# A change to a kernel

A Trainium2 kernel in raw Bass for eight cores. Each change is traced through the code before it is run; then its result is given, and at the end why.

## The inputs

From the reference program:

~~~python
kernel_name = 'mk_hybrid_d1_jaxref_r4_8e6346'
~~~

The reference program's inputs, by name, type and shape, before any split over the cores:

~~~text
L0_attn_a_x: float32 [16, 512, 256]
L0_attn_a_time_maa_x: float32 [1, 1, 256]
L0_attn_a_time_maa_w: float32 [1, 1, 256]
L0_attn_a_time_maa_k: float32 [1, 1, 256]
L0_attn_a_time_maa_v: float32 [1, 1, 256]
L0_attn_a_time_maa_r: float32 [1, 1, 256]
L0_attn_a_maa_w1: float32 [256, 128]
L0_attn_a_maa_w2: float32 [4, 32, 256]
L0_attn_a_decay_w1: float32 [256, 64]
L0_attn_a_decay_w2: float32 [64, 256]
L0_attn_a_time_decay: float32 [1, 1, 256]
L0_attn_a_time_faaaa: float32 [1, 16, 1, 1, 16]
L0_attn_a_Wr: float32 [256, 256]
L0_attn_a_Wk: float32 [256, 256]
L0_attn_a_Wv: float32 [256, 256]
L0_attn_a_Wo: float32 [256, 256]
L0_attn_a_ln_g: float32 [256]
L0_attn_a_ln_b: float32 [256]
L0_attn_b_Wq: float32 [256, 256]
L0_attn_b_Wk: float32 [256, 256]
L0_attn_b_Wv: float32 [256, 256]
L0_attn_b_Wb: float32 [256, 8]
L0_attn_b_ln_w: float32 [256]
L0_attn_b_ln_b: float32 [256]
L0_ffn_router_weight: float32 [16, 256]
L0_ffn_e_bias: float32 [16]
L0_ffn_gate_w: float32 [16, 128, 256]
L0_ffn_up_w: float32 [16, 128, 256]
L0_ffn_down_w: float32 [16, 256, 128]
L0_ffn_sh_gate_w: float32 [256, 256]
L0_ffn_sh_up_w: float32 [256, 256]
L0_ffn_sh_down_w: float32 [256, 256]
~~~

## The kernel

This version passes the check below. Parts that the changes do not touch are left out, as marked.

~~~python
import concourse.bass as bass
from concourse import mybir
from contextlib import ExitStack
CORES, ROWS, T, C = 8, 2, 512, 256
P = 128
NT = T // P
NH = C // P
E, EH = 16, 128
NS = 2
NE = NS + E
SLOTS = 4
RH, RN, RQ = 16, 16, 64
DH, DN, DQ = 8, 32, 32
DB = DQ // 2
DG = T // DQ
EPS = 1e-5
BIG = 1e9
FULL = 2.0 ** 15
XS = FULL / C ** 0.5
ROUTE = 2.5
# ... lines 21 to 27 stand in the diff
    squares.1 use.0.1 decay_rates.0 mix.0.2 norms_sum.1 rates_first.0 use.0.2 norms_root norms_turn norms_max
    factors scale.0.0 decays.0 mix.0.3 scale.0.1 high.0.0 high.0.1 scale.1.0 use.0.3*7 mix_in.1 prep.0
    spread_first.0 decayed_first.0 products.0 scale.1.1 args.0.0 low.0.0.0 low.0.0.1 mix_first.1 scores.0.0
    spread_next.0.0 mix.1.0 intra.0.0*1 low.0.1.0 inter.0.0 norm_y.0.0 args.0.1 low.0.1.1 scores.0.1 turn_y.0.0
    use.1.0 spread_next.0.1 project_y.0.0*2 mix.1.1 high.1.0 high.1.1 low.1.0.0 low.1.0.1 intra.0.1*1
# ... lines 33 to 113 left out
class Ring:
    def __init__(self, sem, tag, banks, names):
        self.banks, self.turn = banks, {name: n for n, name in enumerate(names)}
        self.filled = sem(f"{tag}_filled")
        self.emptied = [sem(f"{tag}{i}_emptied") for i in range(3)]
# ... lines 119 to 125 left out
    def wait_fill(self, eng, name):
        eng.wait_ge(self.filled, self.turn[name] + 1)
        return self.bank(name)
    def empty(self, name):
        return self.emptied[self.turn[name] % 3]
    def wait_empty(self, eng, upto=None):
        last = len(self.turn) if upto is None else self.turn[upto] + 1
# ... lines 133 to 136 left out
def hybrid_layers(nc, x, maa, maa_w1, maa_w2, decay_w1, decay_w2, time_decay, u_col, w_rkvo, ln_a,
# ... lines 138 to 143 left out
    with ctx:
        def sb(name, shape, dt=f32, stack=ctx):
            return stack.enter_context(nc.sbuf_tensor(name, shape, dt))
# ... lines 147 to 154 left out
        def columns(table, widths):
            at, views = 0, {}
# ... lines 157 to 160 left out
        K32, K16 = columns(CC32, CONST32), columns(CC16, CONST16)
        ident, identb = K32["ident"], K16["identb"]
        X, N = ([sb(f"{n}{row}", [P, NT, C]) for row in range(ROWS)] for n in ("X", "N"))
# ... lines 164 to 167 left out
        banks = [ctx.enter_context(nc.psum_tensor(f"bank{i}", [P, 512], f32)) for i in range(8)]
# ... lines 169 to 182 left out
        class Sems:
# ... lines 184 to 189 left out
            def group(self, tag, names):
                return {n: self(f"{tag}_{n}") for n in names.split()}
# ... lines 192 to 196 left out
        class Norms:
            def __init__(self, sem, names):
                self.turn = {name: n + 1 for n, name in enumerate(names)}
                self.var, self.rstd = sem("norm_var"), sem("norm_rstd")
                self.done = [sem(f"normed{row}") for row in range(ROWS)]
# ... lines 202 to 210 left out
            def root(self, pool, row, tiles, name):
                a, b = tiles
                pool.wait_ge(self.var, self.turn[name])
                pool.tensor_tensor(ve[row][:, a:b, 1], ve[row][:, a:b, 0], K32["nhalf"][:, 0:b - a], ALU.pow)\
                    .then_inc(self.rstd, 1)
            def standardise(self, dve, row, tiles, name):
                a, b = tiles
                dve.wait_ge(self.rstd, self.turn[name])
# ... lines 219 to 222 left out
        class Ffn:
# ... lines 224 to 226 left out
            def __init__(self, sem, stack, tag, runs, big, first_waits=(), before_route={}, early={}, silu=False):
                self.runs, self.first_waits, self.before_route = runs, first_waits, before_route
                self.s = sem.group("ffn", " ".join(self.PER_RUN))
# ... lines 230 to 261 left out
            def pe_route(self, pe, k):
                self.wait(pe, "xt", k, 2)
# ... lines 264 to 325 left out
            def act_turn(self, act, k):
                self.wait(act, "tr", k, 1)
                for a, bank in enumerate(self.turned[k]):
                    act.activation(self.x32[k][:, a, :], bank[:, :], ACT.Copy, scale=XS).then_inc(self.s["xt"], 1)
                    act.activation(self.xt[k][:, 0, a, :], bank[:, :], ACT.Copy, scale=XS).then_inc(self.s["xh"], 1)
            def act_route(self, act, k):
                self.wait(act, "lg", k, 1)
                act.activation(self.sc[:, :], CBK[:, 0:NT * E], ACT.Tanh, scale=0.5 / XS).then_inc(self.s["th"], 1)
            def act_parts(self, act, k):
                self.wait(act, "ct", k, 1)
                act.copy(self.by_expert[k], CBK[0:E, :]).then_inc(self.s["cs"], 1)
# ... lines 337 to 451 left out
        with ExitStack() as stack:
            sem = Sems(stack)
            def t(name, shape, dt=f32):
                return sb(name, shape, dt, stack)
# ... lines 456 to 486 left out
            S = t("s", [P, 2, NH, P])
# ... lines 488 to 490 left out
            d_chain, p_zero, d_weights = sem("dve_chain"), sem("pool_cleared"), sem("decay_weights")
# ... lines 492 to 514 left out
            def early(row):
                return second if row == 1 else first
# ... lines 517 to 527 left out
            with nc.Block() as block:
# ... lines 529 to 552 left out
                def _(pe):
# ... lines 554 to 628 left out
                    def decays(row):
# ... lines 630 to 634 left out
                        for i in range(NT):
                            for a in range(NH):
                                rates = WX[row][:, i * C + a * P:i * C + a * P + P]
                                at = 128 + a * 8 + 2 * i
# ... lines 639 to 654 left out
                    def scores(row, i):
# ... lines 656 to 658 left out
                        for a in range(NH):
                            b = late.take(pe, ("score", row, i, a))
                            for c in range(2):
                                at = i * P + c * RQ
# ... lines 663 to 665 left out
                    def carried(row, i, c):
                        b, at = late.bank(("y", row, i)), i * P + c * RQ
# ... lines 668 to 672 left out
                    def intra(row, i):
# ... lines 674 to 691 left out
                        for h in range(RH):
                            for c in range(2):
                                rows = slice(c * RQ, c * RQ + RQ)
# ... lines 695 to 713 left out
                    stages = dict(norms_sum=norms_sum, norms_turn=norms_turn, norms_max=norms_max, down_turn=down_turn,
# ... lines 715 to 721 left out
                def _(act):
# ... lines 723 to 787 left out
                    def prep(row):
                        for a in range(NH):
# ... lines 790 to 794 left out
                            act.sem_inc(late.empty(("kT", row, a)), 1)
                    def args(row, i):
                        for n in range(2):
# ... lines 798 to 804 left out
                            act.sem_inc(late.empty(("arg", row, i, n)), 1)
# ... lines 806 to 820 left out
                    def turn_y(row, i):
# ... lines 822 to 826 left out
                        act.sem_inc(late.empty(("yT", row, i)), 1)
                    stages = dict(squares=squares, high=high, down_square=down_square, down_parts=down_parts,
# ... lines 829 to 833 left out
                def _(dve):
                    link = linker(dve, d_chain)
                    def squares(m):
                        dve.wait_ge(w["sq"], NH * (m + 1))
# ... lines 838 to 842 left out
                    def norms_turn():
                        dve.wait_ge(w["pow"], 1)
                        dve.tensor_tensor(NM[:, :], N2[:, :], RN_[:, :], ALU.mult).then_inc(w["turn"], 1)
                        dve.wait_ge(w["turn"], 1)
                        dve.tensor_tensor(NN[:, 0:NE], NM[:, 0:NE], NM[:, NE:], ALU.mult)
                        link(dve.tensor_tensor(RR[:, 0:NE], RN_[:, 0:NE], RN_[:, NE:], ALU.mult))
                    def norms_max():
                        dve.wait_ge(w["norm"], 3)
                        link(dve.tensor_reduce(MX[:, :], YA[0:2 * NE, P:2 * P], AX.X, ALU.max))
                        dve.tensor_copy(MB[:, :], MX[:, :].to_broadcast([2 * NE, P])).then_inc(w["max"], 1)
# ... lines 853 to 867 left out
                    def down_norms(n):
                        half = slice(NE // 2 * n, NE // 2 * (n + 1))
                        dve.wait_ge(w_in[2], 16)
                        dve.tensor_tensor(D32[:, half, :], D32[:, half, :],
                                          NN[:, half].unsqueeze(2).to_broadcast([P, NE // 2, C]), ALU.mult).then_inc(w["dn"], 1)
# ... lines 873 to 875 left out
                    def down_turn():
                        dve.wait_ge(w["most"], NH)
                        dve.tensor_reduce(DM[:, :], DM2[:, :], AX.X, ALU.max).then_inc(w["turn"], 1)
                    def down_max():
# ... lines 880 to 882 left out
                        dve.tensor_copy(DXB[:, :], DX[0:1, :].to_broadcast([1, P])).then_inc(w["max"], 1)
# ... lines 884 to 907 left out
                            last = dve.tensor_scalar(UB[:, a, :], K32["same16"][:, :], UC[:, a:a + 1], None, ALU.mult)
# ... lines 909 to 913 left out
                    def mix_in(row):
# ... lines 915 to 917 left out
                        dve.wait_ge(R[row]["xt"], 2)
                        dve.tensor_tensor(XX[:, :, :], XT[:, :, 0:T], XT[:, :, 1:T + 1], ALU.subtract).then_inc(R[row]["xx"], 1)
# ... lines 920 to 925 left out
                    def mix(row, f):
# ... lines 927 to 929 left out
                        for a in range(NH):
# ... lines 931 to 934 left out
                            dve.sem_inc(ring.empty(("mix", row, f, a)), 1)
                        xf = XF[:, f % 2, :, :]
                        dve.tensor_tensor(xf, xf, XT[:, :, 1:T + 1], ALU.add).then_inc(R[row]["mixed"], 1)
                    def decay_rates(row):
                        dve.wait_ge(R[row]["we"], 1)
                        dve.tensor_copy(WX[row].rearrange("p (h n) -> p h n", n=RN),
                                        WE[row][:, :].unsqueeze(2).to_broadcast([P, NT * RH, RN])).then_inc(R[row]["wx"], 1)
                    def prep(row):
# ... lines 943 to 945 left out
                        dve.sem_inc(R[row]["s"], 1)
                    def scores(row, i):
                        for n in range(2):
# ... lines 949 to 953 left out
                            dve.sem_inc(late.empty(("score", row, i, n)), 1)
                    def intra(row, i):
                        b = late.wait_fill(dve, ("diag", row, i))
                        link(dve.tensor_tensor(DV[:, :], b[:, 0:C], VV[row][:, i, :], ALU.mult))
                        dve.sem_inc(late.empty(("diag", row, i)), 1)
                        b = late.wait_fill(dve, ("kv", row, i))
                        dve.wait_ge(R[row]["ws"], 1)
                        for c in range(2):
# ... lines 962 to 964 left out
                            if c == 1:
                                dve.sem_inc(late.empty(("kv", row, i)), 1)
# ... lines 967 to 977 left out
                    def inter(row, i):
# ... lines 979 to 984 left out
                        dve.sem_inc(late.empty(("y", row, i)), 1)
# ... lines 986 to 998 left out
                    def project_y(row, i):
                        b = late.wait_fill(dve, ("o", row, i))
                        link(dve.tensor_tensor(X[row][:, i, :], X[row][:, i, :], b[:, 0:C], ALU.add))
                        dve.sem_inc(late.empty(("o", row, i)), 1)
# ... lines 1003 to 1005 left out
                    stages = dict(squares=squares, norms_root=norms_root, norms_turn=norms_turn, norms_max=norms_max,
# ... lines 1007 to 1013 left out
                def _(pool):
# ... lines 1015 to 1026 left out
                    def down_root():
                        pool.wait_ge(w["root"], 2)
                        pool.tensor_tensor(DR[:, :], DSQ[:, :], K32["nhalf"][:, 0:1], ALU.pow).then_inc(w["dpow"], 1)
                    def norm_x(row):
                        norms.root(pool, row, (0, NT), ("x", row))
                    def rates(row, i):
                        for n in range(2):
# ... lines 1034 to 1037 left out
                            pool.tensor_tensor(
                                WM[:, n, :].rearrange("p (h q) -> p h q", q=RQ),
                                WE[row][:, i * RH + 8 * n:i * RH + 8 * n + 8].unsqueeze(2).to_broadcast([P, 8, RQ]),
                                K32["earlier"][:, :].unsqueeze(1).to_broadcast([P, 8, RQ]), ALU.mult).then_inc(R[row]["wm"], 1)
                    def spread(row, i):
# ... lines 1043 to 1046 left out
                        pool.tensor_tensor(
                            RX[:, 0, :, :], RT[row][:, 0, i * P:i * P + P].unsqueeze(1).to_broadcast([P, 8, P]),
                            K32["heads8"][:, :].unsqueeze(2).to_broadcast([P, 8, P]), ALU.mult).then_inc(R[row]["rx0"], 1)
                    def decayed(row, i):
# ... lines 1051 to 1057 left out
                        for c in range(2):
                            rows = slice(c * RQ, c * RQ + RQ)
# ... lines 1060 to 1088 left out
                        pool.tensor_tensor(yve[:, i, 1:2], yve[:, i, 0:1], K32["nhalf"][:, 0:1], ALU.pow)\
# ... lines 1090 to 1101 left out
                    stages = dict(norms_root=norms_root, low=low, down_root=down_root, norm_x=norm_x,
                                  rates_first=rates_first, spread_first=spread_first, decayed_first=decayed_first,
                                  products=products, scores=scores, spread_next=spread_next, inter=inter, turn_y=turn_y, project_y=project_y)
                    follow(ORDER_1, ffn.on_gpsimd(pool), stages)
            sem.end()
        with ExitStack() as stack:
            sem = Sems(stack)
            def t(name, shape, dt=f32):
                return sb(name, shape, dt, stack)
            WKV, WQB = t("WKV", [P, NH, 2 * C]), t("WQB", [P, NH, C + DH])
            LNB = t("LNB", [P, 2, C])
# ... lines 1113 to 1119 stand in the diff
            MAT, INV = t("problems", [P, DQ, DQ]), t("inverses", [P, DQ, DQ])
            TMP = Q[:, :, :].rearrange("p t c -> p (t c)")
            TMP_IN = TMP[:, 0:2 * DB * DB].rearrange("p (b i j) -> p b i j", b=2, i=DB)
# ... lines 1123 to 1136 stand in the diff
            def fills(step):
                name, n = step[0], step[1:]
                return {"project_in": [("x", *n, 0), ("x", *n, 1)], "project": [("kv", *n), ("qb", *n)],
                        "turn": [("t1", *n), ("t2", *n)], "pairs": [("ap", *n)],
                        "apply": [("wk", *n), ("wv", *n)]}.get(name, [])
            def fills_of(on_second):
                return [name for s in ORDER_2 for name in fills(s) if on_second_ring(s) == on_second]
            def on_second_ring(step):
                return step[1] == 1 and step[0] != "apply"
            first, second = Ring(sem, "ring", banks[5:], fills_of(False)), Ring(sem, "ffn_ring", banks[:3], fills_of(True))
            KS, OB, SP = banks[5:]
            def early(row):
                return second if row == 1 else first
            def ring_of(step):
                return second if on_second_ring(step) else first
            late = first
            ffn = Ffn(sem, stack, "fb", [(1, None, True), (0, (norms.done[0], 1 + NT), True), (1, (norms.done[1], 1 + NT), True)],
                      big=(t("fb_x32", [P, NH, T])[:, :, :], t("fb_xt", [P, 2, NH, T], f16)[:, :, :, :],
                           t("fb_hp", [P, 2, 2, 512], f16)[:, :, :, :], t("fb_th", [P, 512])[:, :], t("fb_h", [P, 512])[:, :],
                           [t(f"fb_spread{n}", [P, T])[:, :] for n in range(SLOTS)]),
# ... lines 1157 to 1163 stand in the diff
                    for dst, src in ((WKV[:, :, :], w_delta_kv.rearrange("(a p) n -> p a n", p=P)),
                                     (WQB[:, :, :], w_delta_qb.rearrange("(a p) n -> p a n", p=P)),
                                     (LNB[:, :, :], ln_b.unsqueeze(0).to_broadcast([P, 2, C]))):
                        sp.dma_start(dst, src).then_inc(ld_delta, 16)
                    sp.dma_start(INV[:, :, :].rearrange("p a b -> p (a b)"), lane_eye).then_inc(ld_eye, 16)
                    def pairs(row, i):
                        a_v = a_dram[row].rearrange("(c t h) i j -> t c i h j", t=NT, c=4)
                        halves = (D[row]["st0"], D[row]["st1"])
                        sp.wait_ge(D[row]["a"], i + 1)
                        for c in range(4):
                            sp.dma_start(a_v[i, c], AS[32 * c:32 * c + 32, i % 2, :].rearrange("p (h j) -> p h j", h=DH))\
                              .then_inc(halves[i % 2], 16)
                        if i == NT - 1:
                            for half in halves:
                                sp.wait_ge(half, 8 * 16)
                            sp.dma_start(MAT[:, :, :], a_dram[row]).then_inc(D[row]["mat"], 16)
                    def cross(row, part, step):
# ... lines 1181 to 1183 left out
                        sp.wait_ge(D[row]["inv"], DB - 1 + 8)
                        sp.dma_start(t_dram[row], INV[:, :, :]).then_inc(D[row]["tst"], 16)
                        sp.wait_ge(D[row]["tst"], 16)
# ... lines 1187 to 1196 left out
                    sp.wait_ge(stored, 2 * ROWS * 16)
                @block.tensor
                def _(pe):
                    def project_in(row):
# ... lines 1201 to 1208 left out
                    def project(row, i):
                        pe.wait_ge(ld_delta, 3 * 16)
                        pe.wait_ge(D[row]["xt"], 2)
# ... lines 1212 to 1220 left out
                    def turn(row, i):
                        pe.wait_ge(D[row]["kh"], i + 1)
                        b = early(row).take(pe, ("t1", row, i))
                        for a in range(NH):
                            pe.transpose(b[:, a * P:a * P + P], Q[:, i, a * P:a * P + P], ident[:, :])
                            last = pe.transpose(b[:, C + a * P:C + a * P + P], KH[row][:, i, a * P:a * P + P], ident[:, :])
                        last.then_inc(early(row).filled, 1)
                        b = early(row).take(pe, ("t2", row, i))
                        pe.wait_ge(D[row]["kb"], i + 1)
                        for a in range(NH):
                            last = pe.transpose(b[:, a * P:a * P + P], KB[:, i, a * P:a * P + P], ident[:, :])
                        last.then_inc(early(row).filled, 1)
# ... lines 1233 to 1246 stand in the diff
                            pe.wait_ge(D[row]["tld"], 4 * 16)
                            pe.wait_ge(D[row]["vbb"], NT)
                            if row == 1:
                                pe.wait_ge(D[0]["os"], NT)
                                pe.wait_ge(D[0]["vs"], DG)
                                pe.wait_ge(D[0]["s"], DG)
                        for name, xs in (("wk", KB), ("wv", VB)):
                            b = late.take(pe, (name, row, n))
                            for j in range(2):
                                for h in range(DH):
                                    at = j * C + (h // 4) * P
                                    last = pe.matmul(b[32 * (h % 4):32 * (h % 4) + 32, at:at + P],
                                                     xs[:, 2 * n + j, 32 * h:32 * h + 32], TB[:, 2 * n + j, h, :],
                                                     start=True, stop=True)
                            last.then_inc(late.filled, 1)
                    def solved_values(row, i):
# ... lines 1263 to 1269 stand in the diff
                        if g == 0:
                            late.wait_empty(pe, ("wv", row, 1))
                            pe.wait_ge(D[row]["wk"], NT)
                            pe.wait_ge(D[row]["wv"], NT)
# ... lines 1274 to 1313 stand in the diff
                           before=lambda step: keep_clock(pe, step, IDLE_2, fills, ring_of, ffn))
                @block.scalar
                def _(act):
                    def project_in(row):
                        for a in range(NH):
                            b = early(row).wait_fill(act, ("x", row, a))
                            act.copy(XT[:, a, :], b[:, :]).then_inc(D[row]["xt"], 1)
                            act.wait_ge(D[row]["xt"], a + 1)
                            act.sem_inc(early(row).empty(("x", row, a)), 1)
                    def project(row, i):
                        b = early(row).wait_fill(act, ("kv", row, i))
                        if i >= 1:
                            act.wait_ge(D[row]["ss"], i)
                        act.activation(SQ[:, :], b[:, 0:C], ACT.Square).then_inc(D[row]["sq"], 1)
                        if i >= 2:
                            act.wait_ge(D[row]["vbb"], i - 1)
                        act.copy(KH[row][:, i, :], b[:, 0:C]).then_inc(D[row]["kc"], 1)
# ... lines 1331 to 1333 left out
                        act.copy(Q[:, i, :], b[:, 0:C]).then_inc(D[row]["qk"], 1)
                        act.wait_ge(D[row]["qk"], i + 1)
                        act.sem_inc(early(row).empty(("qb", row, i)), 1)
                    def turn(row, i):
                        b = early(row).wait_fill(act, ("t1", row, i))
                        toks = slice(i * P, i * P + P)
                        act.copy(QT[row][:, :, toks], b[:, 0:C].rearrange("p (a n) -> p a n", a=NH)).then_inc(D[row]["turn"], 1)
                        act.copy(KHT[row][:, :, toks], b[:, C:2 * C].rearrange("p (a n) -> p a n", a=NH)).then_inc(D[row]["turn"], 1)
                        if i == 0:
                            act.wait_ge(D[row]["zero"], 1)
                        else:
                            early(row).wait_fill(act, ("ap", row, i - 1))
                        for h in range(4):
                            rows = slice(DN * h, DN * h + DN)
                            act.copy(KX[rows, :, h, :], b[rows, C:2 * C].rearrange("p (a n) -> p a n", a=NH))\
                               .then_inc(D[row]["kx"], 1)
                        act.wait_ge(D[row]["turn"], 3 * i + 2)
                        act.wait_ge(D[row]["kx"], 4 * i + 4)
                        act.sem_inc(early(row).empty(("t1", row, i)), 1)
                        b = early(row).wait_fill(act, ("t2", row, i))
                        act.copy(KBT[row][:, :, toks], b[:, 0:C].rearrange("p (a n) -> p a n", a=NH)).then_inc(D[row]["turn"], 1)
                        act.wait_ge(D[row]["turn"], 3 * i + 3)
                        act.sem_inc(early(row).empty(("t2", row, i)), 1)
                    def pairs(row, i):
                        b = early(row).wait_fill(act, ("ap", row, i))
# ... lines 1359 to 1364 stand in the diff
                            toks = slice((2 * n + j) * P, (2 * n + j) * P + P)
                            act.activation(KBT[row][:, :, toks], b[:, j * C:j * C + C].rearrange("p (a n) -> p a n", a=NH),
                                           ACT.Copy, scale=-1.0).then_inc(D[row]["wk"], 1)
                        act.wait_ge(D[row]["wk"], 2 * n + 2)
                        act.sem_inc(late.empty(("wk", row, n)), 1)
# ... lines 1370 to 1379 stand in the diff
                            act.copy(O[row][:, g // 4, :], OB[:, 0:C]).then_inc(D[row]["os"], 1)
                    stages = dict(project_in=project_in, project=project, turn=turn, pairs=pairs, apply=apply,
                                  key_state=key_state, update=update)
                    follow(ORDER_2, ffn.on_scalar(act), stages)
                @block.vector
                def _(dve):
                    link = linker(dve, d_chain)
                    def norm_x2(row):
# ... lines 1388 to 1391 left out
                    def project(row, i):
                        b = early(row).wait_fill(dve, ("kv", row, i))
                        dve.wait_ge(D[row]["sq"], i + 1)
                        link(dve.tensor_reduce(SS[:, i, 0, :], SQ[:, :].rearrange("p (h n) -> p h n", n=DN), AX.X, ALU.add))
                        dve.tensor_scalar(SS[:, i, 0, :], SS[:, i, 0, :], 1e-24, None, ALU.max).then_inc(D[row]["ss"], 1)
                        dve.wait_ge(D[row]["qk"], i + 1)
                        sg = SG[:, i % 2, :]
                        link(dve.tensor_scalar(sg, sg, 0.5, 0.5, ALU.mult, ALU.add))
                        dve.tensor_tensor(VB[:, i, :], b[:, C:2 * C], SG[:, i % 2, 0:C], ALU.mult).then_inc(D[row]["vb"], 1)
                        dve.wait_ge(D[row]["vb"], i + 1)
                        dve.sem_inc(early(row).empty(("kv", row, i)), 1)
                        dve.wait_ge(D[row]["kc"], i + 1)
                        dve.wait_ge(D[row]["rn"], i + 1)
# ... lines 1405 to 1418 stand in the diff
                            dve.wait_ge(D[row]["mat"], 16)
                        if step == 0 and r > 1:
                            dve.wait_ge(D[row]["inv"], r - 1)
                        elif step == 1:
                            dve.wait_ge(D[row]["mul"], r)
                        for b in range(2):
                            at, tmp = slice(DB * b, DB * b + r), TMP_IN[:, b, 0:r, 0:r]
                            if step == 0:
                                last = dve.tensor_tensor(tmp, INV[:, at, at],
                                                         MAT[:, DB * b + r, at].unsqueeze(1).to_broadcast([P, r, r]), ALU.mult)
                            else:
                                last = dve.tensor_reduce(INV[:, at, DB * b + r], tmp, AX.X, ALU.add, negate=True)
                        last.then_inc(D[row][("mul", "inv")[step]], 1)
                    def cross(row, part, step):
                        n = DB + part
                        if step == 0:
                            dve.wait_ge(D[row]["inv"], n - 1)
                        else:
                            dve.wait_ge(D[row]["mul"], n)
                        q = 4 * (part % 4)
                        if part < 4:
                            tmp = TMP_BY_K[:, :, :, q:DB]
                            if step == 0:
                                shape = [P, 4, DB, DB - q]
# ... lines 1443 to 1446 left out
                        else:
                            tmp = TMP_BY_R[:, :, :, 0:q + 4]
                            if step == 0:
                                shape = [P, DB, 4, q + 4]
                                t22 = INV[:, DB:DB + q + 4, DB + q:DB + q + 4].rearrange("p k r -> p r k")
                                last = dve.tensor_tensor(tmp, CROSS[:, :, 0:q + 4].unsqueeze(2).to_broadcast(shape),
                                                         t22.unsqueeze(1).to_broadcast(shape), ALU.mult)
                            else:
                                last = dve.tensor_reduce(INV[:, 0:DB, DB + q:DB + q + 4], tmp, AX.X, ALU.add, negate=True)
                        last.then_inc(D[row][("mul", "inv")[step]], 1)
                    def apply(row, n):
# ... lines 1458 to 1475 stand in the diff
                        o = O[row][:, i, :]
                        if part == 0:
                            dve.wait_ge(D[row]["os"], i + 1)
                            link(dve.bn_stats(ostats[:, i, :], o))
                            link(dve.bn_aggr(omv[:, i, :], ostats[:, i, :]))
                            dve.tensor_scalar(ove[:, i, 0:1], omv[:, i, 1:2], EPS, None, ALU.add).then_inc(D[row]["ov"], 1)
                        elif part == 1:
                            dve.wait_ge(ld_delta, 3 * 16)
                            dve.wait_ge(D[row]["orr"], i + 1)
                            link(dve.tensor_scalar(o, o, omv[:, i, 0:1], ove[:, i, 1:2], ALU.subtract, ALU.mult))
                            link(dve.tensor_tensor(o, o, LNB[:, 0, :], ALU.mult))
                        elif part == 2:
                            link(dve.tensor_tensor(o, o, LNB[:, 1, :], ALU.add))
                            link(dve.tensor_tensor(X[row][:, i, :], o, X[row][:, i, :], ALU.add))
                        elif part == 3:
# ... lines 1491 to 1497 stand in the diff
                def _(pool):
                    def norm_x2(row):
                        norms.root(pool, row, (0, NT), ("x", row))
                    def project_in(row):
                        if row == 1:
                            late.wait_fill(pool, ("wv", 0, 1))
                        pool.memset(KX, 0.0).then_inc(D[row]["zero"], 1)
                    def project(row, i):
                        pool.wait_ge(D[row]["ss"], i + 1)
                        pool.tensor_tensor(SS[:, i, 1, :], SS[:, i, 0, :], K32["nhalf"][:, 0:DH], ALU.pow).then_inc(D[row]["rn"], 1)
                        beta = SG[:, i % 2, C:C + DH].unsqueeze(2).to_broadcast([P, DH, DN])
                        pool.wait_ge(D[row]["kh"], i + 1)
                        pool.tensor_tensor(KB[:, i, :].rearrange("p (h n) -> p h n", n=DN),
                                           KH[row][:, i, :].rearrange("p (h n) -> p h n", n=DN), beta, ALU.mult)\
                            .then_inc(D[row]["kb"], 1)
# ... lines 1513 to 1528 stand in the diff
                            pool.memset(tile_of[r - 1], 0.0).then_inc(D[row]["tz"], 1)
                    def finish(row, i, part):
                        if part == 0:
                            pool.wait_ge(D[row]["ov"], i + 1)
                            pool.tensor_tensor(ove[:, i, 1:2], ove[:, i, 0:1], K32["nhalf"][:, 0:1], ALU.pow)\
# ... lines 1534 to 1541 stand in the diff
    import numpy as np
    p = np.arange(P)
    chunk, q = p // RQ, p % RQ
    same = chunk[:, None] == chunk[None, :]
    eye = np.eye(P)
    mats = {
        "ident": eye,
        "before": -(same & (p[:, None] < p[None, :])).astype(np.float32),
        "after": -(same & (p[:, None] > p[None, :])).astype(np.float32),
        "earlier": q[:, None] < np.arange(RQ)[None, :],
        "chunks": -(chunk[:, None] == np.arange(2)[None, :]).astype(np.float32),
# ... lines 1553 to 1560 stand in the diff
    forbid = np.where(np.arange(RQ)[None, :] <= q[:, None], -BIG, 0.0)
    b16 = mybir.dt.np(mybir.dt.bfloat16)
    group_low = np.tile((np.arange(4)[None, :] < np.arange(4)[:, None]).reshape(1, -1), (P, 1))
    expert_low = np.tile((np.arange(E)[None, :] < np.arange(E)[:, None]).reshape(1, -1), (P, 1))
    c16 = np.concatenate([eye, np.tile(forbid, (1, 8)), group_low, expert_low], 1).astype(b16)
    lane_eye = np.tile(np.eye(DQ, dtype=np.float32).reshape(1, -1), (P, 1))
    return np.ascontiguousarray(c32), np.ascontiguousarray(c16), lane_eye
def kernel(**inputs):
    import numpy as np
# ... lines 1570 to 1607 left out
~~~

## The check

Each version is built for the chip and then run in the instruction-level simulator with its race detector on. The run must end, and the outputs must be finite and agree with the reference within bounds. A version can fail by a data race, a semaphore race, a deadlock, NaN or inf, wrong values, a read of memory that it has not written, or a refusal by the build. The simulator fills memory that was never written with NaN and refuses most reads of bytes that still belong to an earlier tile.

## Change 1, to the kernel above

~~~diff
--- before.py
+++ after.py
@@ -21,7 +21,7 @@
 HS = FULL / (C * ROUTE)
 TINY = 1e-30
 CONST32 = {"ident": 128, "before": 128, "after": 128, "earlier": RQ, "chunks": 2, "heads8": 8,
-           "same16": 128, "same32": 128, "heads4": 4, "causal": DQ, "nhalf": 32}
+           "same16": 128, "same32": 128, "causal": 128, "nhalf": 32}
 CONST16 = {"identb": 128, "forbid": 512, "group_low": 16, "expert_low": 256}
 SCHEDULE_1 = """
     norm_x.0 decay_weights mix_in.0*16 mix_first.0*13 mix.0.0 squares.0 use.0.0*7 mix.0.1 norms_sum.0 norm_x.1
@@ -1113,7 +1113,7 @@
             TB = t("solved", [P, NT, DH, P])
             tile_of = [TB[:, i, :, :].rearrange("p h n -> p (h n)") for i in range(NT)]
             XT = tile_of[0].rearrange("p (a n) -> p a n", a=NH)
-            KX, QX = (tile_of[i].rearrange("p (a h n) -> p a h n", a=NH, h=4) for i in (1, 3))
+            KX = tile_of[1].rearrange("p (a h n) -> p a h n", a=NH, h=4)
             Q, KB, VB = t("q", [P, NT, C]), t("kb", [P, NT, C]), t("vb", [P, NT, C])
             SQ, SG, SS = t("sq", [P, C]), t("sg", [P, 2, C + DH]), t("ss", [P, NT, 2, DH])
             AS = t("as", [P, 2, C])
@@ -1123,14 +1123,14 @@
             TMP_BY_K = TMP.rearrange("p (i k j) -> p i k j", i=4, k=DB)
             TMP_BY_R = TMP.rearrange("p (i r k) -> p i r k", i=DB, r=4)
             CROSS = SQ[:, :].rearrange("p (i k) -> p i k", i=DB)
-            VP, S = t("vp", [P, 4, C]), t("d_s", [P, NH, P])
-            KH, KHT, KBT, QT, PT = ([t(f"{n}{row}", shape) for row in range(ROWS)] for n, shape in (
-                ("kh", [P, NT, C]), ("khT", [P, NH, T]), ("kbT", [P, NH, T]), ("qT", [P, NH, T]), ("pT", [P, NT, DH, DQ])))
-            UT, O = KHT, N
+            VP, S, PT, UT = t("vp", [P, 2, C]), t("d_s", [P, 2, NH, P]), t("pT", [P, 2, DH, P]), t("uT", [P, NH, T])
+            KH, KHT, KBT, QT = ([t(f"{n}{row}", shape) for row in range(ROWS)] for n, shape in (
+                ("kh", [P, NT, C]), ("khT", [P, NH, T]), ("kbT", [P, NH, T]), ("qT", [P, NH, T])))
+            O = N
             ostats, omv, ove = (t(n, [P, NT, k]) for n, k in (("ost", 6), ("omv", 2), ("ove", 2)))
-            d_chain, vp_zero = sem("dve_chain"), sem("values_cleared")
+            d_chain = sem("dve_chain")
             ld_delta, ld_eye, stored = sem("delta_loaded"), sem("eye_loaded"), sem("outputs_stored")
-            D = [sem.group(f"d{row}", "zero kx xt vb kb vbb ov orr kc qk sq ss rn kh pt turn exp a st0 st1 mat inv tst mul "
+            D = [sem.group(f"d{row}", "zero kx xt vb kb vbb ov orr kc qk sq ss rn kh ptf pt turn a st0 st1 mat inv tst mul "
                                       "tz tld wv wk ks vs up s o os") for row in range(ROWS)]
             norms = Norms(sem, [("x", s[1]) if s[0] == "norm_x2" else ("y", s[1], s[2]) for s in ORDER_2
                                 if s[0] == "norm_x2" or (s[0] == "finish" and s[3] == 3)])
@@ -1157,7 +1157,7 @@
                       before_route={1: lambda pe: second.wait_empty(pe)}, silu=True,
                       early={2: (KBT[0][:, :, :], QT[0][:, :, :].rearrange("p a t -> p (a t)").bitcast(f16)
                                  .rearrange("p (s a t) -> p s a t", s=2, a=NH),
-                                 PT[0][0:E, :, :, :].rearrange("p t h q -> p (t h q)")[:, 0:T], (banks[5], banks[7]))})
+                                 KHT[0][0:E, 0, :], (banks[5], banks[7]))})
             with nc.Block() as block:
                 @block.sync
                 def _(sp):
@@ -1233,14 +1233,12 @@
                     def pairs(row, i):
                         pe.wait_ge(D[row]["turn"], 3 * i + 3)
                         pe.wait_ge(D[row]["kx"], 4 * i + 4)
-                        pe.wait_ge(D[row]["exp"], i + 1)
                         b = early(row).take(pe, ("ap", row, i))
-                        for at, left, right in ((0, KBT[row], KX), (C, KHT[row], QX)):
-                            for a in range(NH):
-                                for c in range(4):
-                                    rows, toks = slice(32 * c, 32 * c + 32), slice(i * P + 32 * c, i * P + 32 * c + 32)
-                                    last = pe.matmul(b[rows, at + a * P:at + a * P + P], left[:, a, toks], right[:, a, :, rows],
-                                                     start=True, stop=True)
+                        for a in range(NH):
+                            for c in range(4):
+                                rows, toks = slice(32 * c, 32 * c + 32), slice(i * P + 32 * c, i * P + 32 * c + 32)
+                                last = pe.matmul(b[rows, a * P:a * P + P], KBT[row][:, a, toks], KX[:, a, :, rows],
+                                                 start=True, stop=True)
                         last.then_inc(early(row).filled, 1)
                     def apply(row, n):
                         if n == 0:
@@ -1263,7 +1261,7 @@
                         if i >= 1:
                             pe.wait_ge(D[row]["vs"], 4 * i)
                         for a in range(NH):
-                            pe.matmul(KS[:, a * P:a * P + P], UT[row][:, a, i * P:i * P + P], ident[:, :],
+                            pe.matmul(KS[:, a * P:a * P + P], UT[:, a, i * P:i * P + P], ident[:, :],
                                       start=a == 0, stop=False)
                     def key_state(row, g):
                         rows, toks = slice(32 * (g % 4), 32 * (g % 4) + 32), slice(g * 32, g * 32 + 32)
@@ -1274,40 +1272,45 @@
                             solved_values(row, 0)
                         pe.wait_ge(D[row]["s"], g + 1)
                         for a in range(NH):
-                            last = pe.matmul(KS[rows, a * P:a * P + P], KBT[row][:, a, toks], S[:, a, :],
+                            last = pe.matmul(KS[rows, a * P:a * P + P], KBT[row][:, a, toks], S[:, min(g % 4, 1), a, :],
                                              start=False, stop=a == NH - 1)
                         last.then_inc(D[row]["ks"], 1)
-                    def outputs(g):
-                        return OB[32 * (g % 4):32 * (g % 4) + 32, 0:C]
                     def query(row, g):
                         i, c = g // 4, g % 4
-                        if c > 0:
-                            values(row, g - 1)
-                        elif i > 0:
-                            pe.wait_ge(D[row]["os"], i)
-                        for a in range(NH):
-                            pe.matmul(outputs(g)[:, a * P:a * P + P], QT[row][:, a, g * 32:g * 32 + 32], S[:, a, :],
-                                      start=a == 0, stop=False)
-                    def values(row, g):
-                        i, c = g // 4, g % 4
+                        toks = slice(i * P, i * P + P)
+                        if c < NH:
+                            if c == 0 and i > 0:
+                                pe.wait_ge(D[row]["os"], i)
+                            elif c == 1:
+                                pe.wait_ge(D[row]["pt"], NH * i + 1)
+                            for h in range(4):
+                                rows = slice(DN * h, DN * h + DN)
+                                last = pe.matmul(OB[:, h * P:h * P + P], KHT[row][rows, c, toks], QT[row][rows, c, toks],
+                                                 start=True, stop=True, tile_position=(DN * h, 0))
+                            last.then_inc(D[row]["ptf"], 1)
+                        elif c == 3:
+                            pe.wait_ge(D[row]["pt"], NH * i + NH)
+                            for a in range(NH):
+                                pe.matmul(OB[:, a * P:a * P + P], QT[row][:, a, toks], S[:, 0, a, :], start=a == 0, stop=False)
+                    def values(row, i):
                         for h in range(DH):
-                            last = pe.matmul(outputs(g)[:, 32 * h:32 * h + 32], PT[row][:, i, h, :],
-                                             VP[:, c, 32 * h:32 * h + 32], start=False, stop=h == DH - 1)
-                        if c == 3:
-                            last.then_inc(D[row]["o"], 1)
+                            last = pe.matmul(OB[:, DN * h:DN * h + DN], PT[:, i % 2, h, :], VP[:, i % 2, DN * h:DN * h + DN],
+                                             start=False, stop=h == DH - 1)
+                        last.then_inc(D[row]["o"], 1)
                     def update(row, g):
                         i, c = g // 4, g % 4
+                        rows = slice(32 * c, 32 * c + 32)
                         pe.wait_ge(D[row]["vs"], g + 1)
                         if g < DG - 1:
                             for a in range(NH):
-                                last = pe.matmul(SP[:, a * P:a * P + P], KH[row][:, i, a * P:a * P + P],
-                                                 VP[:, c, a * P:a * P + P], start=g == 0 and a == 0,
-                                                 stop=True, skip_group_check=True)
+                                last = pe.matmul(SP[:, a * P:a * P + P], KH[row][rows, i, a * P:a * P + P],
+                                                 VP[rows, i % 2, a * P:a * P + P], start=g == 0 and a == 0,
+                                                 stop=True, skip_group_check=True, tile_position=(32 * c, 0))
                             last.then_inc(D[row]["up"], 1)
                             if c == 3:
                                 solved_values(row, i + 1)
                         if c == 3:
-                            values(row, g)
+                            values(row, i)
                     stages = dict(project_in=project_in, project=project, turn=turn, pairs=pairs, apply=apply,
                                   key_state=key_state, query=query, update=update)
                     follow(ORDER_2, ffn.on_tensor(pe), stages,
@@ -1359,6 +1362,8 @@
                         if i >= 2:
                             act.wait_ge((D[row]["st0"], D[row]["st1"])[i % 2], 64 * (i // 2))
                         act.copy(AS[:, i % 2, :], b[:, 0:C]).then_inc(D[row]["a"], 1)
+                        act.wait_ge(D[row]["a"], i + 1)
+                        act.sem_inc(early(row).empty(("ap", row, i)), 1)
                     def apply(row, n):
                         b = late.wait_fill(act, ("wk", row, n))
                         for j in range(2):
@@ -1370,10 +1375,8 @@
                     def key_state(row, g):
                         c = g % 4
                         rows = slice(32 * c, 32 * c + 32)
-                        if g == 0:
-                            act.wait_ge(vp_zero, 1)
                         act.wait_ge(D[row]["ks"], g + 1)
-                        act.copy(VP[rows, c, :], KS[rows, 0:C]).then_inc(D[row]["vs"], 1)
+                        act.copy(VP[rows, (g // 4) % 2, :], KS[rows, 0:C]).then_inc(D[row]["vs"], 1)
                     def update(row, g):
                         if g % 4 == 3:
                             act.wait_ge(D[row]["o"], g // 4 + 1)
@@ -1405,14 +1408,13 @@
                         kh = KH[row][:, i, :].rearrange("p (h n) -> p h n", n=DN)
                         dve.tensor_tensor(kh, kh, SS[:, i, 1, :].unsqueeze(2).to_broadcast([P, DH, DN]), ALU.mult)\
                            .then_inc(D[row]["kh"], 1)
-                    def pairs(row, i):
-                        b = early(row).wait_fill(dve, ("ap", row, i))
-                        dve.wait_ge(D[row]["a"], i + 1)
-                        dve.tensor_tensor(PT[row][:, i, :, :], b[:, C:2 * C].rearrange("p (h n) -> p h n", n=DQ),
-                                          K32["causal"][:, :].unsqueeze(1).to_broadcast([P, DH, DQ]), ALU.mult)\
-                           .then_inc(D[row]["pt"], 1)
-                        dve.wait_ge(D[row]["pt"], i + 1)
-                        dve.sem_inc(early(row).empty(("ap", row, i)), 1)
+                    def query(row, g):
+                        i, c = g // 4, g % 4
+                        if c < NH:
+                            dve.wait_ge(D[row]["ptf"], NH * i + c + 1)
+                            dve.tensor_tensor(PT[:, i % 2, 4 * c:4 * c + 4, :], OB[:, :].rearrange("p (h q) -> p h q", h=4),
+                                              K32["causal"][:, :].unsqueeze(1).to_broadcast([P, 4, P]), ALU.mult)\
+                               .then_inc(D[row]["pt"], 1)
                     def invert(row, r, step):
                         if r == 1 and step == 0:
                             dve.wait_ge(ld_eye, 16)
@@ -1458,18 +1460,18 @@
                         if n == 0:
                             if row == 1:
                                 dve.wait_ge(D[0]["o"], NT)
-                            dve.memset(S[:, :, :], 0.0).then_inc(D[row]["s"], 1)
+                            dve.memset(S[:, 0, :, :], 0.0).then_inc(D[row]["s"], 1)
                         b = late.wait_fill(dve, ("wv", row, n))
                         for j in range(2):
                             toks = slice((2 * n + j) * P, (2 * n + j) * P + P)
-                            dve.tensor_copy(UT[row][:, :, toks], b[:, j * C:j * C + C].rearrange("p (a n) -> p a n", a=NH))\
+                            dve.tensor_copy(UT[:, :, toks], b[:, j * C:j * C + C].rearrange("p (a n) -> p a n", a=NH))\
                                .then_inc(D[row]["wv"], 1)
                         dve.wait_ge(D[row]["wv"], 2 * n + 2)
                         dve.sem_inc(late.empty(("wv", row, n)), 1)
                     def update(row, g):
                         if g < DG - 1:
                             dve.wait_ge(D[row]["up"], g + 1)
-                            dve.tensor_tensor(S[:, :, :], SP[:, 0:C].rearrange("p (a n) -> p a n", a=NH),
+                            dve.tensor_tensor(S[:, min((g + 1) % 4, 1), :, :], SP[:, 0:C].rearrange("p (a n) -> p a n", a=NH),
                                               K32["same32"][:, :].unsqueeze(1).to_broadcast([P, NH, P]), ALU.mult)\
                                .then_inc(D[row]["s"], 1)
                     def finish(row, i, part):
@@ -1491,7 +1493,7 @@
                             norms.moments(dve, link, row, (i, i + 1))
                         else:
                             norms.standardise(dve, row, (i, i + 1), ("y", row, i))
-                    stages = dict(norm_x2=norm_x2, project=project, pairs=pairs, invert=invert, cross=cross, apply=apply, update=update,
+                    stages = dict(norm_x2=norm_x2, project=project, invert=invert, cross=cross, apply=apply, query=query, update=update,
                                   finish=finish)
                     follow(ORDER_2, ffn.on_vector(dve, link), stages)
                 @block.gpsimd
@@ -1513,16 +1515,6 @@
                         pool.wait_ge(D[row]["vb"], i + 1)
                         vb = VB[:, i, :].rearrange("p (h n) -> p h n", n=DN)
                         pool.tensor_tensor(vb, vb, beta, ALU.mult).then_inc(D[row]["vbb"], 1)
-                    def turn(row, i):
-                        pool.wait_ge(D[row]["turn"], 3 * i + 1)
-                        if i >= 1:
-                            early(row).wait_fill(pool, ("ap", row, i - 1))
-                        toks = slice(i * P, i * P + P)
-                        for a in range(NH):
-                            last = pool.tensor_tensor(
-                                QX[:, a, :, :], QT[row][:, a, toks].unsqueeze(1).to_broadcast([P, 4, P]),
-                                K32["heads4"][:, :].unsqueeze(2).to_broadcast([P, 4, P]), ALU.mult)
-                        last.then_inc(D[row]["exp"], 1)
                     def invert(row, r, step):
                         if step == 1 and r <= NT:
                             early(row).wait_fill(pool, ("ap", row, NT - 1))
@@ -1534,8 +1526,7 @@
                                 .then_inc(D[row]["orr"], 1)
                         elif part == 3:
                             norms.root(pool, row, (i, i + 1), ("y", row, i))
-                    pool.memset(VP[:, :, :], 0.0).then_inc(vp_zero, 1)
-                    stages = dict(norm_x2=norm_x2, project_in=project_in, project=project, turn=turn, invert=invert, finish=finish)
+                    stages = dict(norm_x2=norm_x2, project_in=project_in, project=project, invert=invert, finish=finish)
                     follow(ORDER_2, ffn.on_gpsimd(pool), stages)
             sem.end()
 def constants():
@@ -1553,8 +1544,7 @@
         "heads8": p[:, None] // RN == np.arange(8)[None, :],
         "same16": p[:, None] // RN == p[None, :] // RN,
         "same32": p[:, None] // DN == p[None, :] // DN,
-        "heads4": p[:, None] // DN == np.arange(4)[None, :],
-        "causal": np.arange(DQ)[None, :] >= (p % DQ)[:, None],
+        "causal": p[None, :] >= p[:, None],
         "nhalf": np.full((P, 32), -0.5),
     }
     c32 = np.concatenate([np.asarray(mats[k], np.float32) for k in CONST32], 1)
~~~

### Trace

1. The diff, hunk by hunk.
 - `CONST32`: `heads4` (4 columns) goes; `causal` grows from 32 to 128.
 - `QX` (`tile_of[3]`) goes; `KX` stays on `tile_of[1]`.
 - `VP` becomes [P,2,C], `S` [P,2,NH,P], `PT` [P,2,DH,P] shared by rows, `UT` [P,NH,T] shared by rows and no longer `KHT`. `exp` and `vp_zero` go; `ptf` arrives.
 - Ffn `early`: `KHT[0][0:E, 0, :]` replaces `PT[0]`.
 - PE: `pairs` fills only columns 0:256; `key_state` picks a slot of `S`; `query` builds score products in OB in two halves; `values` runs once per 128-token tile; `update` uses 32 rows with `tile_position`.
 - ACT: `pairs` empties the "ap" slot; `key_state` writes `VP[rows, (g // 4) % 2]`.
 - DVE: `pairs` goes; `query` arrives; `S` and `UT` indexing change.
 - Pool: `turn` and the `VP` memset go.
 - `constants()`: `causal` becomes a 128-by-128 triangle.

2. Arithmetic. Previously each group of 32 tokens read the state at its own start, plus a 32-wide causal product. Now `query` at c = 3 multiplies a whole tile of `QT` by `S[:, 0]`, and `values` adds `PT` times `VP` for 128 keys. The mask `p[None, :] >= p[:, None]` has keys on partitions and queries on the free axis, and `pe.matmul(OB[:, h*P:...], KHT..., QT...)` yields keys by queries. SP only adds `KH` times `VP` and is never decayed, so the state at a group start equals the tile-start state plus the earlier keys of the tile. The `same32` mask keeps the per-head blocks, which match the per-head products. The two forms agree.

3. Slots of `S`. `update` writes slot `min((g + 1) % 4, 1)`: g = 0, 1, 2 give slot 1, g = 3 gives slot 0. `key_state` reads `min(g % 4, 1)`: g = 0 gives 0, g = 1, 2, 3 give 1, g = 4 gives 0. Could slot 0 be overwritten before `query` at c = 3 reads it? Its writer waits `up >= 4`, incremented by PE in `update(3)`. The Trainium skill's TensorE page states that MATMULs complete in program order, and `query(3)` must stand before `update(3)`, because the old `query` read the state that `update` replaces and both `values` calls depended on that order. Slot 1 at g = 1: `key_state(1)` has read it before `up` = 2. Slot 1 needs no memset, since `key_state(1)` waits `s >= 2`. For row 1 the memset of slot 0 waits `D[0]["o"] >= NT`. Closed.

4. OB and the new handshake, tile i.
 - c = 0: PE waits `os >= i` for i > 0, writes OB, `ptf` = 2i+1. DVE waits exactly that, reads OB, `pt` = 2i+1.
 - c = 1: PE waits `pt >= 2i+1`, writes OB, `ptf` = 2i+2; DVE gives `pt` = 2i+2.
 - c = 3: PE waits `pt >= 2i+2` and writes OB columns 0:256.
 - `update(4i+3)`: `values` accumulates, `o` = i+1; ACT copies OB and gives `os`.
 For i = 3 the last values are `ptf` = 8, `pt` = 8, `o` = 4. No cross-engine overlap on OB remains. Row 1 at i = 0 has no `os` wait of its own, but `apply(1, 0)` on PE waits `D[0]["os"] >= NT`. The ring also owns bank 6; `late.wait_empty(pe, ("wv", row, 1))` in `solved_values` at tile 0 frees it for the scan.

5. Deadlock? All engines follow one ORDER_2. PE `query(1)` needs only DVE `query(0)`, which needs only PE `query(0)`; PE `query(3)` needs DVE `query(1)`. No wait points to a later step. ORDER_2 is not printed, but PE already had a `query` stage, so the names exist there.

6. Accumulation bits. The c = 3 matmul with a = 0 has `start=True`, clearing the bank's bits and setting columns 0:128; a = 1 with `start=False` finds its bits clear and overwrites the stale scores. `values` then finds all 256 columns set and adds. The four score matmuls each have `start=True` on disjoint columns; clearing bits does not touch the data already written. Correct.

7. `VP` without zeros. `update` reads only `rows`, written by ACT before `vs >= g + 1`. `values` reads all 128 partitions after `vs >= 4i+4`. Slot reuse at g = 8: ACT waits `ks >= 9`, and PE `key_state(8)` follows `values` of tile 0. `PT` slot reuse is covered the same way through `ptf`.

8. Row tiles. `update` has K = 32 at partitions 32c with `tile_position=(32 * c, 0)`, which matches the operands' start at 0, 32, 64, 96. Successive row tiles into SP are separated: `update(g+1)` waits `vs >= g+2`, which needs `ks`, then `s >= g+2`, then `up >= g+1`.
 In `query`, h = 0..3 issues four matmuls from row tiles 0, 32, 64, 96 back to back into bank 6, all 128 partitions, with nothing between them. The Trainium skill's PSUM page states that TensorE writes from different row tiles of one tiling mode into one bank × quadrant raise a collision on the chip, and that software has to order them. That is a real hazard on silicon. In the check, the question is whether the simulator treats two instructions of one in-order PE queue as conflicting; the bytes are disjoint and one engine issues them. The printed material does not settle that, so this stays an open risk of kind B.

9. The "ap" ring slot. ACT reads the bank, waits `a >= i + 1`, then increments `early(row).empty(("ap", row, i))`: one increment per turn, as before. DVE no longer reads this bank. PE fills columns 0:256 and ACT reads `b[:, 0:C]` only. KX reuse in ACT `turn` still waits the fill of ap i−1.

10. Orders lost with DVE `pairs` and Pool `turn`. DVE `invert` writes TMP, which is Q. It waits `mat >= 16`; SP issued that DMA after both `st` halves, each after `a`, which follows PE's fill of "ap", hence PE's transposes of Q. Pool's `tile_of` memsets still wait the fill of the last "ap". No printed line still names `exp`, `vp_zero` or `heads4`.

11. `UT` shared by rows. Row 1's copies on DVE follow its wait for `D[0]["o"] >= NT`, by which time PE has finished every `solved_values` of row 0. `KHT` now survives for `query`; the fills were complete at `turn >= 3i+3`, waited by PE `pairs`.
 The early buffer `KHT[0][0:E, 0, :]` is [16, 512], the shape of the replaced slice. Run 2 is gated by `norms.done[1]` at 1+NT, after row 1's scan, so row 0's readers are finished.

12. Legality and space. The DVE multiply takes one PSUM input and one SBUF broadcast. Pool touches no PSUM. Growth: `UT` +4096, `S` +1024, `VP` −2048, `PT` 0 (8192 before and after), constants +368 bytes: 3440 bytes per partition. The total cannot be formed because allocations are left out.

13. Weighing. No wait cycle, no unordered cross-engine access, no unwritten read and no arithmetic error was found. The first risk is the four row tiles in one bank at `query`, then a tight SBUF total. The riskiest new access is DVE's read of OB between the two score halves, closed by `pe.wait_ge(D[row]["pt"], NH * i + 1)`. The forecast is that the version passes, with the row-tile rule as the main doubt.

Verdict before the run: it passes the check (chance of passing: 64 in 100).

### Result

The version failed with a data race.

~~~text
PsumBankConflict: PSUM bank conflict (core 0): PE WRITE(bank6) and the earlier PE WRITE(bank6) both use PSUM bank 6, partitions 0-31, and nothing orders them: the earlier instruction is PE instruction #1726 and engine PE is only synchronized with PE instructions through #1717. PSUM collision: two Tensor Engine matmuls from different row tiles (stationary operands at SBUF partitions 0 and 32, tiling mode 32x128) write the same PSUM bank quadrant (partitions 0-127 and 0-127) without ordering. The PE array runs different row tiles of one tiling mode concurrently; on trn2 this is NRT error 1004 (PSUM_COLLISION) at 4 or more fp32 columns per matmul and silently wrong sums at 1-2 columns.
Prior Instruction I-4072 :  PE Matmult out=[dt.float32@bank6_set:[[512, 128], [1, 128]]] in=[dt.float32@qT0_set:[[1024, 32], [1, 128]], dt.float32@khT0_set:[[1024, 32], [1, 128]]] start_tensor_calc=True stop_tensor_calc=True tile_size=(32, 128) tile_position=(0, 0) 
Current Instruction I-4073 :  PE Matmult out=[dt.float32@bank6_set+128:[[512, 128], [1, 128]]] in=[dt.float32@qT0_set+32768:[[1024, 32], [1, 128]], dt.float32@khT0_set+32768:[[1024, 32], [1, 128]]] start_tensor_calc=True stop_tensor_calc=True tile_size=(32, 128) tile_position=(32, 0) 
~~~

## Trying a fix

Step 8 found this fault: `query` issues the h = 0 and h = 1 matmuls, I-4072 and I-4073, from row tiles at partitions 0 and 32 into bank 6. PE is synchronized only through #1717, before #1726. Each matmul therefore needs a completion count that PE waits for before the next row tile.

~~~diff
--- before.py
+++ after.py
@@ -1286,7 +1286,8 @@
                             for h in range(4):
                                 rows = slice(DN * h, DN * h + DN)
-                                last = pe.matmul(OB[:, h * P:h * P + P], KHT[row][rows, c, toks], QT[row][rows, c, toks],
-                                                 start=True, stop=True, tile_position=(DN * h, 0))
-                            last.then_inc(D[row]["ptf"], 1)
+                                if h > 0:
+                                    pe.wait_ge(D[row]["ptf"], 4 * (NH * i + c) + h)
+                                pe.matmul(OB[:, h * P:h * P + P], KHT[row][rows, c, toks], QT[row][rows, c, toks],
+                                          start=True, stop=True, tile_position=(DN * h, 0)).then_inc(D[row]["ptf"], 1)
                         elif c == 3:
                             pe.wait_ge(D[row]["pt"], NH * i + NH)
@@ -1412,5 +1413,5 @@
                         i, c = g // 4, g % 4
                         if c < NH:
-                            dve.wait_ge(D[row]["ptf"], NH * i + c + 1)
+                            dve.wait_ge(D[row]["ptf"], 4 * (NH * i + c + 1))
                             dve.tensor_tensor(PT[:, i % 2, 4 * c:4 * c + 4, :], OB[:, :].rearrange("p (h q) -> p h q", h=4),
                                               K32["causal"][:, :].unsqueeze(1).to_broadcast([P, 4, P]), ALU.mult)\
~~~

Each row tile now starts after the previous one has completed, and DVE waits for all four counts of its half: 4, 8, up to 32 per row. PE waits only for its own earlier matmuls, so no cycle arises, and `pt` orders the next half. The row tiles of `update` are already ordered through `up`, `s`, `ks` and `vs`. No memory is added. A second fault hidden behind this first stop remains the main risk. Chance of passing: 84 in 100.

The patched version passed the check.

The run confirms that the added PE waits order the four row tiles in all halves, and the check found no second fault behind the first; the patched version was not run on a chip. It cures the fault: each wait separates two writes that the rule keeps apart. It keeps the whole change; only the four score matmuls of a half now run one after another. The printed code shows no other place to mend.

## Why change 1 failed

The Trainium skill's PSUM page and the message state the rule that decides: two different row tiles of one tiling mode may not write the same bank and quadrant at once, and software must order them. Before the change, `pairs` multiplied all 128 partitions of `KHT` by the masked `QX`, so the scores came from a single row tile. On a chip that page measured error 1004 at four or more fp32 columns; each matmul here writes 128.

The trace in hindsight. Step 8 reached the place, then let it go. It left the hazard open because "the bytes are disjoint and one engine issues them". Neither reason answers a rule stated per bank and quadrant for two TensorE writes. The loop showed four start partitions, one bank and no wait, on the first `query` already. Step 13 should have ranked that above a pass.

Step 4 tested only cross-engine overlap on OB, not PE against PE. It also misplaced a line: `late.wait_empty(pe, ("wv", row, 1))` stands in PE `key_state` under `if g == 0:`, ahead of the call `solved_values(row, 0)`. That slip does not change the order it argued for.

The same step 8 treated `update` correctly: its row tiles into SP are separated by `vs`, `ks`, `s` and `up`. The patched version leaves those lines alone and passes. Step 12's 3440 bytes recounts correctly, and the space risk in step 13 did not come true.

To carry over. When a kernel issues matmuls from different row tiles of one tiling mode, check whether any two write the same PSUM bank and quadrant with nothing that makes the later one wait until the earlier one has completed. In-order issue on PE and disjoint columns do not make that safe on trn2.
